# DLRM tower: embedding gathers, pairwise dot products and a three-layer MLP

A Trainium2 kernel in raw Bass, and a series of changes to it. Each change is traced through the code, then its result is given.

The kernel treats the batch in `TILES` tiles of 128 rows; for each, the gpsimd queue gathers 27 embedding rows per sample, and tensor transposes them in seven groups through `ps_t`. Scalar and vector split each group, and the tables' first-layer weights, into a high and a low part in `emb_x`, `w_hi` and `w_lo`, so that three matmuls per table accumulate layer 1 in one of the two `ps_acc` banks. Sixteen gram units per tile rotate over three `ps_gram` banks, and scalar and vector take their blocks in turn; vector packs the pair sums with the dense context and a column of ones into `cols`. Tensor transposes `cols` in three chunks through `ps_late` (in the last tile through `ps_gram`), and the late steps of tile t - 1 (column chunks, ReLU, layer 2) run during tile t; layer 3 of tile t - 2 follows in tile t, and the last tile finishes what is left. All order between the engines comes from counted semaphores.

## The inputs

The reference program's inputs, by name, type and shape:

~~~text
dense_ctx: float32 [2048, 16]
ids: int32 [2048, 27]
tbl_0: float32 [1000, 128]
tbl_1: float32 [12500, 128]
tbl_2: float32 [1250, 128]
tbl_3: float32 [125000, 128]
tbl_4: float32 [12500, 128]
tbl_5: float32 [1000, 128]
tbl_6: float32 [1000, 128]
tbl_7: float32 [12500, 128]
tbl_8: float32 [1250, 128]
tbl_9: float32 [12500, 128]
tbl_10: float32 [1250, 128]
tbl_11: float32 [12500, 128]
tbl_12: float32 [12500, 128]
tbl_13: float32 [12500, 128]
tbl_14: float32 [1250, 128]
tbl_15: float32 [1000, 128]
tbl_16: float32 [12500, 128]
tbl_17: float32 [12500, 128]
tbl_18: float32 [1000, 128]
tbl_19: float32 [1000, 128]
tbl_20: float32 [1000, 128]
tbl_21: float32 [1000, 128]
tbl_22: float32 [1000, 128]
tbl_23: float32 [1000, 128]
tbl_24: float32 [1000, 128]
tbl_25: float32 [1000, 128]
tbl_26: float32 [1000, 128]
W_top1: float32 [3823, 512]
b_top1: float32 [512]
W_top2: float32 [512, 256]
b_top2: float32 [256]
W_top3: float32 [256, 1]
~~~

## The kernel

This version passes the check below.

~~~python
import concourse.bass as bass
from concourse import mybir
from contextlib import ExitStack
def dlrm_tower_kernel(nc, dense_ctx, ids, tables, w_top1, b_top1, w_top2, b_top2, w_top3, out):
    fp32 = mybir.dt.float32
    fp32r = mybir.dt.float32r
    i32 = mybir.dt.int32
    ALU = mybir.AluOpType
    ACT = mybir.ActivationFunctionType
    P = 128
    BATCH, NF = ids.shape
    D = tables[0].shape[1]
    NCTX = dense_ctx.shape[1]
    K1, H1 = w_top1.shape
    H2 = w_top2.shape[1]
    TILES = BATCH // P
    NPAIR = NF * (NF - 1) // 2
    NCOL = NPAIR + NCTX + 1
    assert D == P and K1 == NF * D + NCOL - 1 and H1 == 512 and BATCH % P == 0
    GF = 4
    GROUPS = [list(range(f, min(f + GF, NF))) for f in range(0, NF, GF)]
    NG = len(GROUPS)
    COL_CHUNKS = [(c, min(P, NCOL - c)) for c in range(0, NCOL, P)]
    NCC = len(COL_CHUNKS)
    FULL = NCOL // P
    REST = NCOL - FULL * P
    CHUNK_ENDS = [max(f for f in range(NF) if f * (NF - 1) - f * (f - 1) // 2 < (n + 1) * P)
                  for n in range(FULL)]
    K2 = H1 // P
    PER = H1 // H2
    STAGES = 6
    Q = 32
    NJ = P // Q
    GE = NF + 1
    XW = 2 * GE
    QB = 2
    UNITS = Q // QB
    BANKS = 3
    ctx = ExitStack()
    with ctx:
        def sb(name, shape, dt=fp32):
            return ctx.enter_context(nc.sbuf_tensor(name, shape, dt))
        def ps(name, shape):
            return ctx.enter_context(nc.psum_tensor(name, shape, fp32))
        def sem(name):
            return ctx.enter_context(nc.semaphore(name))
        w_hi = sb("w_hi", [P, NF, H1], fp32r)
        w_lo = sb("w_lo", [P, NF, H1], fp32r)
        w_cols = sb("w_cols", [P, NCC, H1])
        w_2 = sb("w_2", [P, K2, H2])
        emb_x = sb("emb_x", [P, 2, P, Q], fp32r)
        emb = sb("emb", [P, NF * D])
        g_buf = sb("g_buf", [P, 2 * Q * XW])
        gram = sb("gram", [P, NF, NF])
        cols = sb("cols", [P, NCOL])
        ctx_rows = sb("ctx_rows", [P, TILES, NCTX])
        cols_t = sb("cols_t", [P, NCC * P])
        h1 = sb("h1", [P, H1])
        h1_t = sb("h1_t", [P, H1])
        h2 = sb("h2", [P, H2])
        b2_rows = sb("b2_rows", [P, H2])
        w3_rows = sb("w3_rows", [P, H2])
        ident = sb("ident", [P, P])
        idx = sb("idx", [P, TILES, NF], i32)
        idx_first = sb("idx_first", [P, NF], i32)
        y = sb("y", [P, TILES])
        g_raw = g_buf[:, 0:Q * XW].rearrange("p (q n) -> p q n", n=XW)
        g_turned = g_buf[:, Q * XW:2 * Q * XW].rearrange("p (n f) -> p n f", f=Q)
        stage = g_buf[:, 0:STAGES * H1].rearrange("p (s n) -> p s n", s=STAGES)
        ps_t = ps("ps_t", [P, 2, GF * P])
        ps_acc = ps("ps_acc", [P, 2, H1])
        ps_gram = ps("ps_gram", [P, BANKS, 512])
        ps_late = ps("ps_late", [P, 512])
        s_ids = sem("s_ids")
        s_ids_first = sem("s_ids_first")
        s_ctx = sem("s_ctx")
        s_const = sem("s_const")
        s_w_raw = [sem(f"s_w_raw{s}") for s in range(STAGES)]
        s_w_late = sem("s_w_late")
        s_gather = [sem(f"s_gather{g}") for g in range(NG)]
        s_zero = sem("s_zero")
        s_ident = sem("s_ident")
        s_pads = sem("s_pads")
        s_ones = sem("s_ones")
        s_w_hi = sem("s_w_hi")
        s_w_lo = sem("s_w_lo")
        s_pe_t = sem("s_pe_t")
        s_emb_hi = sem("s_emb_hi")
        s_emb_lo = sem("s_emb_lo")
        s_emb_mm = sem("s_emb_mm")
        s_gram = sem("s_gram")
        s_act_raw = sem("s_act_raw")
        s_dve_raw = sem("s_dve_raw")
        s_turned = sem("s_turned")
        s_sum = sem("s_sum")
        s_cols = sem("s_cols")
        s_cols_t = sem("s_cols_t")
        s_cols_out = sem("s_cols_out")
        s_acc = sem("s_acc")
        s_h1 = sem("s_h1")
        s_h1_t = sem("s_h1_t")
        s_h1_out = sem("s_h1_out")
        s_l2 = sem("s_l2")
        s_h2 = sem("s_h2")
        s_y = sem("s_y")
        s_stored = sem("s_stored")
        def emb_part(part, f):
            return emb_x[:, part, :, f]
        def group_part(part, g):
            return emb_x[:, part, :, GROUPS[g][0]:GROUPS[g][-1] + 1]
        def turned_bank(n, g):
            return ps_t[:, n % 2, 0:GF * P].rearrange("p (b f) -> p b f", f=GF)[:, :, 0:len(GROUPS[g])]
        def gram_weights(q):
            return emb_x[:, 0, NJ * q:NJ * (q + 1), :].rearrange("p j f -> p (j f)")
        def gram_stream(q):
            return emb_x[:, :, NJ * q:NJ * (q + 1), 0:GE].rearrange("p x j f -> p j x f")
        def raw_blocks(t, j, k):
            rows = slice(j * Q, (j + 1) * Q)
            bank = (UNITS * t + k) % BANKS
            source = ps_gram[rows, bank, 0:QB * NJ * XW].rearrange("p (q n) -> p q n", q=QB)
            return g_raw[rows, k * QB:(k + 1) * QB, :], source[:, :, j * XW:(j + 1) * XW]
        block = ctx.enter_context(nc.Block())
        @block.sync
        def _(sp):
            def load_weights(c):
                s = c % STAGES
                if c >= STAGES:
                    sp.wait_ge(s_w_lo, c - STAGES + 1)
                sp.dma_start(stage[:, s, :], w_top1[c * P:(c + 1) * P, :]).then_inc(s_w_raw[s], 16)
            sp.dma_start(idx_first[:, :], ids.rearrange("(p t) f -> p t f", t=TILES)[:, 0, :]
                         ).then_inc(s_ids_first, 16)
            for c in range(NF):
                load_weights(c)
                if c == GROUPS[0][-1]:
                    sp.dma_start(idx[:, :, :].rearrange("p t f -> p (t f)"),
                                 ids.rearrange("(p t) f -> p (t f)", t=TILES)).then_inc(s_ids, 16)
            sp.dma_start(w_cols[:, 0:FULL, :], w_top1[NF * D:(NF + FULL) * D, :].rearrange(
                "(c p) n -> p c n", p=P)).then_inc(s_w_late, 16)
            sp.dma_start(w_cols[0:REST - 1, FULL, :], w_top1[(NF + FULL) * D:K1, :]
                         ).then_inc(s_w_late, 16)
            sp.dma_start(w_cols[REST - 1:REST, FULL, :], b_top1.rearrange("(o n) -> o n", o=1)
                         ).then_inc(s_w_late, 16)
            sp.dma_start(w_2[:, :, :], w_top2.rearrange("(k p) n -> p k n", p=P)
                         ).then_inc(s_w_late, 16)
            rows = dense_ctx.rearrange("(q j t) c -> j q (t c)", j=NJ, t=TILES)
            for j in range(NJ):
                sp.dma_start(ctx_rows[j * Q:(j + 1) * Q, :, :].rearrange("p t c -> p (t c)"),
                             rows[j, :, :]).then_inc(s_ctx, 16)
            sp.wait_ge(s_y, TILES)
            sp.dma_start(out.rearrange("(p t) o -> p (t o)", t=TILES),
                         y[:, :]).then_inc(s_stored, 16)
            sp.wait_ge(s_stored, 16)
        @block.gpsimd
        def _(pool):
            pool.memset(ident[:, :], 0.0).then_inc(s_zero, 1)
            pool.wait_ge(s_zero, 1)
            pool.affine_select(out=ident[:, :], in_=ident[:, :], compare_op=ALU.not_equal, fill=1.0,
                               base=0, pattern=[[-1, P]], channel_multiplier=1).then_inc(s_ident, 1)
            pool.wait_ge(s_ids_first, 16)
            for t in range(TILES):
                if t == 1:
                    pool.wait_ge(s_ids, 16)
                for g in range(NG):
                    if t > 0:
                        pool.wait_ge(s_pe_t, NG * (t - 1) + g + 1)
                    for f in GROUPS[g]:
                        rows = idx_first[:, f:f + 1] if t == 0 else idx[:, t, f:f + 1]
                        pool.indirect_dma_start(
                            out=emb[:, f * D:(f + 1) * D], out_offset=None, in_=tables[f],
                            in_offset=bass.IndirectOffsetOnAxis(ap=rows, axis=0)
                        ).then_inc(s_gather[g], 16)
        @block.tensor
        def _(pe):
            def turn_group(t, g):
                n = NG * t + g
                pe.wait_ge(s_gather[g], (t + 1) * 16 * len(GROUPS[g]))
                if n >= 2:
                    pe.wait_ge(s_emb_lo, n - 1)
                for i, f in enumerate(GROUPS[g]):
                    last = pe.transpose(turned_bank(n, g)[:, :, i], emb[:, f * D:(f + 1) * D],
                                        ident[:, :])
                last.then_inc(s_pe_t, 1)
            def multiply(t, f):
                g = f // GF
                if f == 0 and t >= 2:
                    pe.wait_ge(s_h1, t - 1)
                if f == GROUPS[g][0]:
                    pe.wait_ge(s_emb_lo, NG * t + g + 1)
                    if t == 0:
                        pe.wait_ge(s_w_lo, GROUPS[g][-1] + 1)
                acc = ps_acc[:, t % 2, :]
                pe.matmul(acc, emb_part(0, f), w_hi[:, f, :], start=(f == 0), stop=False)
                pe.matmul(acc, emb_part(0, f), w_lo[:, f, :], start=False, stop=False)
                last = pe.matmul(acc, emb_part(1, f), w_hi[:, f, :], start=False, stop=False)
                if f == GROUPS[g][-1]:
                    last.then_inc(s_emb_mm, 1)
            def multiply_group(t, g):
                for f in GROUPS[g]:
                    multiply(t, f)
            def gram_unit(t, k):
                if k == 0:
                    pe.wait_ge(s_emb_lo, NG * t + NG)
                    if t == 0:
                        pe.wait_ge(s_pads, 1)
                n = UNITS * t + k
                if n >= BANKS:
                    m = n - BANKS
                    if m % 2 == 0:
                        pe.wait_ge(s_act_raw, m // 2 + 1)
                    else:
                        pe.wait_ge(s_dve_raw, m // 2 + 1)
                for i in range(QB):
                    q = k * QB + i
                    last = pe.matmul(
                        ps_gram[:, n % BANKS, i * NJ * XW:(i + 1) * NJ * XW],
                        gram_weights(q), gram_stream(q), start=True, stop=True)
                last.then_inc(s_gram, 1)
            def turn_chunk(n, out):
                c, k = COL_CHUNKS[n]
                turned = out[0:k, :].rearrange("p (q j) -> p j q", j=NJ)
                return pe.transpose(turned, cols[:, c:c + k], ident[:, :])
            def multiply_chunk(t, n):
                k = COL_CHUNKS[n][1]
                return pe.matmul(ps_acc[:, t % 2, :], cols_t[0:k, n * P:(n + 1) * P],
                                 w_cols[0:k, n, :], start=False, stop=(n == NCC - 1))
            def turn_columns(t):
                pe.wait_ge(s_cols, t + 1)
                if t > 0:
                    pe.wait_ge(s_h2, t)
                if t == 0:
                    pe.wait_ge(s_ones, 1)
                for n in range(NCC):
                    last = turn_chunk(n, ps_late[:, n * P:(n + 1) * P])
                last.then_inc(s_cols_t, 1)
            def turn_last_chunk(t, n):
                pe.wait_ge(s_cols, t + 1 + n)
                turn_chunk(n, ps_gram[:, n, 0:P]).then_inc(s_cols_t, 1)
            def multiply_columns(t):
                pe.wait_ge(s_cols_out, t + 1)
                if t == 0:
                    pe.wait_ge(s_w_late, 64)
                for n in range(NCC):
                    last = multiply_chunk(t, n)
                last.then_inc(s_acc, 1)
            def multiply_last_chunk(t, n):
                pe.wait_ge(s_cols_out, t + 1 + n)
                last = multiply_chunk(t, n)
                if n == NCC - 1:
                    last.then_inc(s_acc, 1)
            def turn_h1(t):
                pe.wait_ge(s_h1, t + 1)
                for k in range(K2):
                    last = pe.transpose(ps_late[:, k * P:(k + 1) * P], h1[:, k * P:(k + 1) * P],
                                        ident[:, :])
                last.then_inc(s_h1_t, 1)
            def layer_2(t):
                pe.wait_ge(s_h1_out, t + 1)
                for k in range(K2):
                    last = pe.matmul(ps_late[:, 0:H2], h1_t[:, k * P:(k + 1) * P], w_2[:, k, :],
                                     start=(k == 0), stop=(k == K2 - 1))
                last.then_inc(s_l2, 1)
            BEFORE_UNIT = [2, 0, 0, 2, 0, 0, 2, 0, 0, 2, 0, 0, 0, 0, 1, 0]
            assert len(BEFORE_UNIT) == UNITS and sum(BEFORE_UNIT) <= NF - 4 * GF
            pe.wait_ge(s_ident, 1)
            turn_group(0, 0)
            turn_group(0, 1)
            for t in range(TILES - 1):
                multiply_group(t, 0)
                turn_group(t, 2)
                multiply_group(t, 1)
                turn_group(t, 3)
                multiply_group(t, 2)
                if t > 0:
                    turn_columns(t - 1)
                turn_group(t, 4)
                if t > 0:
                    multiply_columns(t - 1)
                multiply_group(t, 3)
                turn_group(t, 5)
                if t > 0:
                    turn_h1(t - 1)
                turn_group(t, 6)
                f = 4 * GF
                for k in range(UNITS):
                    for _ in range(BEFORE_UNIT[k]):
                        multiply(t, f)
                        f += 1
                    gram_unit(t, k)
                    if k in (8, 12):
                        turn_group(t + 1, (k - 8) // 4)
                if t > 0:
                    layer_2(t - 1)
                while f < NF:
                    multiply(t, f)
                    f += 1
            t = TILES - 1
            todo = list(range(NF))
            def multiply_next(count):
                for _ in range(count):
                    multiply(t, todo.pop(0))
            turn_group(t, 2)
            multiply_next(4)
            turn_group(t, 3)
            multiply_next(3)
            turn_group(t, 4)
            multiply_next(2)
            turn_columns(t - 1)
            turn_group(t, 5)
            multiply_columns(t - 1)
            multiply_next(2)
            turn_h1(t - 1)
            turn_group(t, 6)
            layer_2(t - 1)
            for k in range(UNITS):
                if k in (3, 6, 9):
                    multiply_next(2)
                gram_unit(t, k)
            multiply_next(len(todo))
            pe.wait_ge(s_h2, t)
            turn_last_chunk(t, 0)
            turn_last_chunk(t, 1)
            multiply_last_chunk(t, 0)
            multiply_last_chunk(t, 1)
            turn_last_chunk(t, 2)
            multiply_last_chunk(t, 2)
            turn_h1(t)
            layer_2(t)
        @block.scalar
        def _(act):
            def split_weights(c):
                act.wait_ge(s_w_raw[c % STAGES], 16 * (c // STAGES + 1))
                act.activation(w_hi[:, c, :], stage[:, c % STAGES, :],
                               ACT.Copy).then_inc(s_w_hi, 1)
            def split_group(t, g):
                n = NG * t + g
                act.wait_ge(s_pe_t, n + 1)
                if t > 0:
                    act.wait_ge(s_emb_mm, n - NG + 1)
                    act.wait_ge(s_gram, UNITS * t)
                act.activation(group_part(0, g), turned_bank(n, g),
                               ACT.Copy).then_inc(s_emb_hi, 1)
            def take_columns(t):
                act.wait_ge(s_cols_t, t + 1)
                if t > 0:
                    act.wait_ge(s_acc, t)
                act.activation(cols_t[:, 0:FULL * P], ps_late[:, 0:FULL * P], ACT.Copy)
                act.activation(cols_t[0:REST, FULL * P:NCC * P], ps_late[0:REST, FULL * P:NCC * P],
                               ACT.Copy).then_inc(s_cols_out, 1)
            def take_last_columns(t):
                act.wait_ge(s_acc, t)
                for n, (c, k) in enumerate(COL_CHUNKS):
                    act.wait_ge(s_cols_t, t + 1 + n)
                    act.activation(cols_t[0:k, n * P:(n + 1) * P], ps_gram[0:k, n, 0:P],
                                   ACT.Copy).then_inc(s_cols_out, 1)
            def relu_h1(t):
                act.wait_ge(s_acc, t + 1)
                if t > 0:
                    act.wait_ge(s_h1_t, t)
                act.activation(h1[:, :], ps_acc[:, t % 2, :], ACT.Relu).then_inc(s_h1, 1)
            def take_h1(t):
                act.wait_ge(s_h1_t, t + 1)
                if t > 0:
                    act.wait_ge(s_l2, t)
                act.activation(h1_t[:, :], ps_late[:, :], ACT.Copy).then_inc(s_h1_out, 1)
            def take_blocks(t, k):
                act.wait_ge(s_gram, UNITS * t + k + 1)
                if k == 0:
                    if t == 0:
                        act.wait_ge(s_w_lo, NF)
                    else:
                        act.wait_ge(s_turned, t)
                for j in range(NJ):
                    target, source = raw_blocks(t, j, k)
                    last = act.activation(target, source, ACT.Copy)
                last.then_inc(s_act_raw, 1)
            act.dma_start(b2_rows[:, :], b_top2.partition_broadcast(P)).then_inc(s_const, 16)
            act.dma_start(w3_rows[:, :],
                          w_top3.rearrange("k o -> (k o)").partition_broadcast(P)
                          ).then_inc(s_const, 16)
            for t in range(TILES - 1):
                for g in range(NG):
                    if t == 0:
                        for c in GROUPS[g]:
                            split_weights(c)
                    split_group(t, g)
                    if t > 0 and g == 3:
                        take_columns(t - 1)
                    if t > 0 and g == 4:
                        relu_h1(t - 1)
                    if t > 0 and g == 5:
                        take_h1(t - 1)
                for k in range(0, UNITS, 2):
                    take_blocks(t, k)
            t = TILES - 1
            for g in range(5):
                split_group(t, g)
            take_columns(t - 1)
            split_group(t, 5)
            relu_h1(t - 1)
            split_group(t, 6)
            take_h1(t - 1)
            for k in range(0, UNITS, 2):
                take_blocks(t, k)
            take_last_columns(t)
            relu_h1(t)
            take_h1(t)
        @block.vector
        def _(dve):
            def split_weights(c):
                dve.wait_ge(s_w_hi, c + 1)
                dve.tensor_tensor(w_lo[:, c, :], stage[:, c % STAGES, :],
                                  w_hi[:, c, :].bitcast(fp32),
                                  ALU.subtract).then_inc(s_w_lo, 1)
            def split_group(t, g):
                n = NG * t + g
                dve.wait_ge(s_emb_hi, n + 1)
                dve.tensor_tensor(group_part(1, g), turned_bank(n, g),
                                  group_part(0, g).bitcast(fp32),
                                  ALU.subtract).then_inc(s_emb_lo, 1)
            def take_blocks(t, k):
                dve.wait_ge(s_gram, UNITS * t + k + 1)
                if t == 0 and k == 1:
                    dve.wait_ge(s_w_lo, NF)
                for j in range(NJ):
                    target, source = raw_blocks(t, j, k)
                    last = dve.tensor_copy(target, source)
                last.then_inc(s_dve_raw, 1)
            def turn_blocks(t):
                dve.wait_ge(s_act_raw, UNITS // 2 * (t + 1))
                dve.wait_ge(s_dve_raw, UNITS // 2 * (t + 1))
                dve.transpose(g_turned.rearrange("p n f -> p (n f)"),
                              g_raw.rearrange("p q n -> p n q")).then_inc(s_turned, 1)
            def add_parts(t):
                dve.wait_ge(s_turned, t + 1)
                dve.tensor_tensor(gram[:, :, :], g_turned[:, 0:NF, 0:NF],
                                  g_turned[:, GE:GE + NF, 0:NF], ALU.add).then_inc(s_sum, 1)
            def pack_pairs(t, f_from, f_to):
                if f_from == 0:
                    dve.wait_ge(s_sum, t + 1)
                    if t == 0:
                        dve.wait_ge(s_ctx, 16 * NJ)
                    else:
                        dve.wait_ge(s_cols_t, t)
                    dve.tensor_copy(cols[:, NPAIR:NPAIR + NCTX], ctx_rows[:, t, :])
                for f in range(f_from, f_to):
                    c = f * (NF - 1) - f * (f - 1) // 2
                    last = dve.tensor_tensor(cols[:, c:c + NF - 1 - f], gram[:, f + 1:NF, f],
                                             g_turned[:, GE + f, f + 1:NF], ALU.add)
                    if f == NF - 2 or t == TILES - 1 and f in CHUNK_ENDS:
                        last.then_inc(s_cols, 1)
            def layer_3(t):
                if t == 0:
                    dve.wait_ge(s_const, 32)
                dve.wait_ge(s_l2, t + 1)
                dve.tensor_tensor(h2[:, :], ps_late[:, 0:H2], b2_rows[:, :],
                                  ALU.add).then_inc(s_h2, 1)
                dve.wait_ge(s_h2, t + 1)
                dve.scalar_tensor_tensor(out=h2[:, :], in0=h2[:, :], scalar=0.0,
                                         in1=w3_rows[:, :], op0=ALU.max, op1=ALU.mult,
                                         accum_out=y[:, t:t + 1]).then_inc(s_y, 1)
            dve.memset(emb_x[:, :, :, NF:Q].bitcast(fp32), 0.0).then_inc(s_pads, 1)
            dve.memset(cols[:, NCOL - 1:NCOL], 1.0).then_inc(s_ones, 1)
            for t in range(TILES - 1):
                for g in range(NG):
                    if t == 0:
                        for c in GROUPS[g]:
                            split_weights(c)
                    split_group(t, g)
                    if t > 0:
                        if g == 0:
                            turn_blocks(t - 1)
                        if g == 1:
                            add_parts(t - 1)
                            pack_pairs(t - 1, 0, 10)
                        if g == 2:
                            pack_pairs(t - 1, 10, NF - 1)
                            if t > 1:
                                layer_3(t - 2)
                for k in range(1, UNITS, 2):
                    take_blocks(t, k)
            t = TILES - 1
            split_group(t, 0)
            split_group(t, 1)
            turn_blocks(t - 1)
            split_group(t, 2)
            layer_3(t - 2)
            add_parts(t - 1)
            split_group(t, 3)
            pack_pairs(t - 1, 0, NF - 1)
            split_group(t, 4)
            split_group(t, 5)
            split_group(t, 6)
            layer_3(t - 1)
            for k in range(1, UNITS, 2):
                take_blocks(t, k)
            turn_blocks(t)
            add_parts(t)
            pack_pairs(t, 0, NF - 1)
            layer_3(t)
N_TABLES = 27
_INS = (["dense_ctx", "ids"] + [f"tbl_{i}" for i in range(N_TABLES)]
        + ["W_top1", "b_top1", "W_top2", "b_top2", "W_top3"])
def kernel(**inputs):
    import numpy as np
    import concourse.bacc as bacc
    from concourse.bass_utils import run_bass_kernel_spmd
    nc = bacc.Bacc("TRN2", target_bir_lowering=False, num_devices=1)
    arrays, aps = {}, {}
    for name in _INS:
        a = np.ascontiguousarray(inputs[name])
        arrays[f"in_{name}"] = a
        aps[name] = nc.dram_tensor(f"in_{name}", a.shape, mybir.dt.from_np(a.dtype),
                                   kind="ExternalInput").ap()
    batch = inputs["ids"].shape[0]
    out = nc.dram_tensor("out", (batch, 1), mybir.dt.float32, kind="ExternalOutput").ap()
    dlrm_tower_kernel(nc, aps["dense_ctx"], aps["ids"], [aps[f"tbl_{i}"] for i in range(N_TABLES)],
                      aps["W_top1"], aps["b_top1"], aps["W_top2"], aps["b_top2"], aps["W_top3"], out)
    r = run_bass_kernel_spmd(nc, [arrays], core_ids=[0])
    return r.results[0]["out"]
~~~

## The check

Each version is built for the chip and then run in the instruction-level simulator with its race detector on. The run must end, and the outputs must be finite and agree with the reference within bounds. A version can fail by a data race (a PSUM bank conflict among them), a semaphore race, a deadlock, NaN or inf, wrong values, a read of memory that it has not written, or a refusal by the build. The simulator fills memory that was never written with NaN and refuses most reads of bytes that still belong to an earlier tile.

## Change 1, to the kernel above

~~~diff
--- before.py
+++ after.py
@@ -156,18 +156,15 @@
             pool.wait_ge(s_zero, 1)
             pool.affine_select(out=ident[:, :], in_=ident[:, :], compare_op=ALU.not_equal, fill=1.0,
                                base=0, pattern=[[-1, P]], channel_multiplier=1).then_inc(s_ident, 1)
-            pool.wait_ge(s_ids_first, 16)
+            pool.wait_ge(s_ids, 16)
             for t in range(TILES):
-                if t == 1:
-                    pool.wait_ge(s_ids, 16)
                 for g in range(NG):
                     if t > 0:
                         pool.wait_ge(s_pe_t, NG * (t - 1) + g + 1)
                     for f in GROUPS[g]:
-                        rows = idx_first[:, f:f + 1] if t == 0 else idx[:, t, f:f + 1]
                         pool.indirect_dma_start(
                             out=emb[:, f * D:(f + 1) * D], out_offset=None, in_=tables[f],
-                            in_offset=bass.IndirectOffsetOnAxis(ap=rows, axis=0)
+                            in_offset=bass.IndirectOffsetOnAxis(ap=idx[:, t, f:f + 1], axis=0)
                         ).then_inc(s_gather[g], 16)
         @block.tensor
         def _(pe):
~~~

The gpsimd queue now waits once on `s_ids` before its first gather and takes the row numbers of every tile, the first included, from `idx`, leaving `idx_first` loaded but unread. Two things are to be checked: whether the load of `idx` on the sync queue completes without depending on any gather, and whether `idx[:, 0, f:f + 1]` holds the rows that `idx_first` supplied.

On the sync queue the load into `idx` stands under `if c == GROUPS[0][-1]:`, so only the load of `idx_first` and `load_weights(0)` to `load_weights(3)` precede it. The wait `sp.wait_ge(s_w_lo, c - STAGES + 1)` applies from `c` = 6 on. Loads from `c` = 10 on do hang on gathers, because vector splits weight 4 only after `split_group(0, 0)`, but they come after the `idx` load. That load is therefore issued without any wait and adds 16 to `s_ids`. The Trainium skill's page "DMA: Bandwidth & Descriptors" states that the full 16 means all data has landed, so `pool.wait_ge(s_ids, 16)` passes with `idx` complete.

The pattern `"(p t) f -> p (t f)"` puts row `p * TILES + t` of `ids` at `idx[p, t, :]`, which for t = 0 is row `p * TILES`. `idx_first` was cut by `"(p t) f -> p t f"` with `[:, 0, :]`, which is also row `p * TILES`. The gathers of the first tile take the same row numbers, and the one wait stands ahead of the whole loop on the queue.

Verdict: it passes the check.

Result: the version passed the check.

## Change 2, on top of change 1

~~~diff
--- before.py
+++ after.py
@@ -127,13 +127,10 @@
                 if c >= STAGES:
                     sp.wait_ge(s_w_lo, c - STAGES + 1)
                 sp.dma_start(stage[:, s, :], w_top1[c * P:(c + 1) * P, :]).then_inc(s_w_raw[s], 16)
-            sp.dma_start(idx_first[:, :], ids.rearrange("(p t) f -> p t f", t=TILES)[:, 0, :]
-                         ).then_inc(s_ids_first, 16)
+            sp.dma_start(idx[:, :, :].rearrange("p t f -> p (t f)"),
+                         ids.rearrange("(p t) f -> p (t f)", t=TILES)).then_inc(s_ids, 16)
             for c in range(NF):
                 load_weights(c)
-                if c == GROUPS[0][-1]:
-                    sp.dma_start(idx[:, :, :].rearrange("p t f -> p (t f)"),
-                                 ids.rearrange("(p t) f -> p (t f)", t=TILES)).then_inc(s_ids, 16)
             sp.dma_start(w_cols[:, 0:FULL, :], w_top1[NF * D:(NF + FULL) * D, :].rearrange(
                 "(c p) n -> p c n", p=P)).then_inc(s_w_late, 16)
             sp.dma_start(w_cols[0:REST - 1, FULL, :], w_top1[(NF + FULL) * D:K1, :]
@@ -162,9 +159,10 @@
                     if t > 0:
                         pool.wait_ge(s_pe_t, NG * (t - 1) + g + 1)
                     for f in GROUPS[g]:
+                        rows = idx_first[:, f:f + 1] if t == 0 else idx[:, t, f:f + 1]
                         pool.indirect_dma_start(
                             out=emb[:, f * D:(f + 1) * D], out_offset=None, in_=tables[f],
-                            in_offset=bass.IndirectOffsetOnAxis(ap=idx[:, t, f:f + 1], axis=0)
+                            in_offset=bass.IndirectOffsetOnAxis(ap=rows, axis=0)
                         ).then_inc(s_gather[g], 16)
         @block.tensor
         def _(pe):
@@ -389,15 +387,16 @@
                 for k in range(0, UNITS, 2):
                     take_blocks(t, k)
             t = TILES - 1
-            for g in range(5):
+            for g in range(NG):
                 split_group(t, g)
-            take_columns(t - 1)
-            split_group(t, 5)
-            relu_h1(t - 1)
-            split_group(t, 6)
-            take_h1(t - 1)
             for k in range(0, UNITS, 2):
                 take_blocks(t, k)
+                if k == 4:
+                    take_columns(t - 1)
+                if k == 8:
+                    relu_h1(t - 1)
+                if k == 12:
+                    take_h1(t - 1)
             take_last_columns(t)
             relu_h1(t)
             take_h1(t)
@@ -481,15 +480,16 @@
             turn_blocks(t - 1)
             split_group(t, 2)
             layer_3(t - 2)
+            split_group(t, 3)
             add_parts(t - 1)
-            split_group(t, 3)
-            pack_pairs(t - 1, 0, NF - 1)
             split_group(t, 4)
+            pack_pairs(t - 1, 0, 10)
             split_group(t, 5)
+            pack_pairs(t - 1, 10, NF - 1)
             split_group(t, 6)
-            layer_3(t - 1)
             for k in range(1, UNITS, 2):
                 take_blocks(t, k)
+            layer_3(t - 1)
             turn_blocks(t)
             add_parts(t)
             pack_pairs(t, 0, NF - 1)
~~~

The load of `idx` replaces that of `idx_first`, the first tile's gathers take their rows from `idx_first`, and the last tile's scalar and vector work is reordered. Two things are to be checked: whether `idx_first` is written before the gathers read it, and whether scalar's `split_group(t, 6)` can finish before `take_columns(t - 1)` raises the `s_cols_out` that `multiply_columns(t - 1)` awaits.

For t = 0 the gathers take `rows = idx_first[:, f:f + 1]`. The diff removes the sync queue's `sp.dma_start(idx_first[:, :], ...` and puts a load into `idx` in its place. The wait ahead of the gathers is `pool.wait_ge(s_ids, 16)`, which counts that load of `idx`. When the first gather of table 0 is issued, `idx_first` is still as `sb("idx_first", [P, NF], i32)` allocated it. The gather reads memory that was never written and is refused.

The second place holds a further fault. With t = `TILES - 1`, scalar's `split_group(t, 6)` waits for `turn_group(t, 6)`. On tensor that stands behind `multiply_columns(t - 1)`, which waits for `s_cols_out` to reach t. Earlier tiles have given t - 1; the missing increment is `take_columns(t - 1)`, now behind `split_group(t, 6)` on scalar. Tensor would stop even earlier, at `turn_columns(t - 1)`, because vector's `pack_pairs(t - 1, 10, NF - 1)` now stands behind `split_group(t, 5)`, which needs the `turn_group(t, 5)` that follows `turn_columns(t - 1)`. These circles close only in the last tile, so the unwritten `idx_first` in the first tile is met first.

Verdict: it reads memory that it has not written, or goes out of bounds.

Result: the version read memory that it had not written, or went out of bounds.

~~~text
RuntimeError: Attempt to read data for sbuf tensor idx_first (id: 24) accessed memory that's uninitialized
~~~

## Change 3, on top of change 1

~~~diff
--- before.py
+++ after.py
@@ -72,7 +72,6 @@
         ps_gram = ps("ps_gram", [P, BANKS, 512])
         ps_late = ps("ps_late", [P, 512])
         s_ids = sem("s_ids")
-        s_ids_first = sem("s_ids_first")
         s_ctx = sem("s_ctx")
         s_const = sem("s_const")
         s_w_raw = [sem(f"s_w_raw{s}") for s in range(STAGES)]
@@ -127,13 +126,10 @@
                 if c >= STAGES:
                     sp.wait_ge(s_w_lo, c - STAGES + 1)
                 sp.dma_start(stage[:, s, :], w_top1[c * P:(c + 1) * P, :]).then_inc(s_w_raw[s], 16)
-            sp.dma_start(idx_first[:, :], ids.rearrange("(p t) f -> p t f", t=TILES)[:, 0, :]
-                         ).then_inc(s_ids_first, 16)
+            sp.dma_start(idx[:, :, :].rearrange("p t f -> p (t f)"),
+                         ids.rearrange("(p t) f -> p (t f)", t=TILES)).then_inc(s_ids, 16)
             for c in range(NF):
                 load_weights(c)
-                if c == GROUPS[0][-1]:
-                    sp.dma_start(idx[:, :, :].rearrange("p t f -> p (t f)"),
-                                 ids.rearrange("(p t) f -> p (t f)", t=TILES)).then_inc(s_ids, 16)
             sp.dma_start(w_cols[:, 0:FULL, :], w_top1[NF * D:(NF + FULL) * D, :].rearrange(
                 "(c p) n -> p c n", p=P)).then_inc(s_w_late, 16)
             sp.dma_start(w_cols[0:REST - 1, FULL, :], w_top1[(NF + FULL) * D:K1, :]
@@ -229,9 +225,11 @@
                 for n in range(NCC):
                     last = turn_chunk(n, ps_late[:, n * P:(n + 1) * P])
                 last.then_inc(s_cols_t, 1)
-            def turn_last_chunk(t, n):
-                pe.wait_ge(s_cols, t + 1 + n)
-                turn_chunk(n, ps_gram[:, n, 0:P]).then_inc(s_cols_t, 1)
+            def turn_last_columns(t):
+                pe.wait_ge(s_h2, t)
+                for n in range(NCC):
+                    pe.wait_ge(s_cols, t + 1 + n)
+                    turn_chunk(n, ps_gram[:, n, 0:P]).then_inc(s_cols_t, 1)
             def multiply_columns(t):
                 pe.wait_ge(s_cols_out, t + 1)
                 if t == 0:
@@ -239,11 +237,11 @@
                 for n in range(NCC):
                     last = multiply_chunk(t, n)
                 last.then_inc(s_acc, 1)
-            def multiply_last_chunk(t, n):
-                pe.wait_ge(s_cols_out, t + 1 + n)
-                last = multiply_chunk(t, n)
-                if n == NCC - 1:
-                    last.then_inc(s_acc, 1)
+            def multiply_last_columns(t):
+                for n in range(NCC):
+                    pe.wait_ge(s_cols_out, t + 1 + n)
+                    last = multiply_chunk(t, n)
+                last.then_inc(s_acc, 1)
             def turn_h1(t):
                 pe.wait_ge(s_h1, t + 1)
                 for k in range(K2):
@@ -256,8 +254,8 @@
                     last = pe.matmul(ps_late[:, 0:H2], h1_t[:, k * P:(k + 1) * P], w_2[:, k, :],
                                      start=(k == 0), stop=(k == K2 - 1))
                 last.then_inc(s_l2, 1)
-            BEFORE_UNIT = [2, 0, 0, 2, 0, 0, 2, 0, 0, 2, 0, 0, 0, 0, 1, 0]
-            assert len(BEFORE_UNIT) == UNITS and sum(BEFORE_UNIT) <= NF - 4 * GF
+            BEFORE_UNIT = [2, 1, 1, 0, 1, 1, 0, 1, 1, 0, 1, 1, 0, 1, 0, 0]
+            assert len(BEFORE_UNIT) == UNITS and sum(BEFORE_UNIT) == NF - 4 * GF
             pe.wait_ge(s_ident, 1)
             turn_group(0, 0)
             turn_group(0, 1)
@@ -287,39 +285,29 @@
                         turn_group(t + 1, (k - 8) // 4)
                 if t > 0:
                     layer_2(t - 1)
-                while f < NF:
-                    multiply(t, f)
-                    f += 1
             t = TILES - 1
             todo = list(range(NF))
             def multiply_next(count):
                 for _ in range(count):
                     multiply(t, todo.pop(0))
-            turn_group(t, 2)
-            multiply_next(4)
-            turn_group(t, 3)
-            multiply_next(3)
-            turn_group(t, 4)
-            multiply_next(2)
-            turn_columns(t - 1)
-            turn_group(t, 5)
-            multiply_columns(t - 1)
-            multiply_next(2)
-            turn_h1(t - 1)
-            turn_group(t, 6)
-            layer_2(t - 1)
+            for g, count in ((2, 4), (3, 2), (4, 2), (5, 1), (6, 1)):
+                turn_group(t, g)
+                multiply_next(count)
             for k in range(UNITS):
-                if k in (3, 6, 9):
-                    multiply_next(2)
+                if k == 2:
+                    turn_columns(t - 1)
+                if k == 6:
+                    multiply_columns(t - 1)
+                if k == 10:
+                    turn_h1(t - 1)
+                if k == 14:
+                    layer_2(t - 1)
+                if k in (3, 5, 8, 9, 12, 13):
+                    multiply_next(1)
                 gram_unit(t, k)
             multiply_next(len(todo))
-            pe.wait_ge(s_h2, t)
-            turn_last_chunk(t, 0)
-            turn_last_chunk(t, 1)
-            multiply_last_chunk(t, 0)
-            multiply_last_chunk(t, 1)
-            turn_last_chunk(t, 2)
-            multiply_last_chunk(t, 2)
+            turn_last_columns(t)
+            multiply_last_columns(t)
             turn_h1(t)
             layer_2(t)
         @block.scalar
@@ -389,15 +377,16 @@
                 for k in range(0, UNITS, 2):
                     take_blocks(t, k)
             t = TILES - 1
-            for g in range(5):
+            for g in range(NG):
                 split_group(t, g)
-            take_columns(t - 1)
-            split_group(t, 5)
-            relu_h1(t - 1)
-            split_group(t, 6)
-            take_h1(t - 1)
             for k in range(0, UNITS, 2):
                 take_blocks(t, k)
+                if k == 4:
+                    take_columns(t - 1)
+                if k == 8:
+                    relu_h1(t - 1)
+                if k == 12:
+                    take_h1(t - 1)
             take_last_columns(t)
             relu_h1(t)
             take_h1(t)
@@ -481,15 +470,16 @@
             turn_blocks(t - 1)
             split_group(t, 2)
             layer_3(t - 2)
+            split_group(t, 3)
             add_parts(t - 1)
-            split_group(t, 3)
-            pack_pairs(t - 1, 0, NF - 1)
             split_group(t, 4)
+            pack_pairs(t - 1, 0, 10)
             split_group(t, 5)
+            pack_pairs(t - 1, 10, NF - 1)
             split_group(t, 6)
-            layer_3(t - 1)
             for k in range(1, UNITS, 2):
                 take_blocks(t, k)
+            layer_3(t - 1)
             turn_blocks(t)
             add_parts(t)
             pack_pairs(t, 0, NF - 1)
~~~

All row numbers are loaded into `idx` first, `BEFORE_UNIT` places every remaining `multiply` between gram units, and the last tile's work is reordered on three engines. Two things are to be checked: whether the last tile's waits among tensor, scalar and vector form no cycle, and whether `BEFORE_UNIT` issues `multiply` exactly once for each `f` from `4 * GF` to `NF - 1`.

Take t = `TILES - 1`. Vector runs `pack_pairs(t - 1, 10, NF - 1)` before `split_group(t, 6)`, and gram unit 0 waits for that split, so `turn_columns(t - 1)` at `k == 2` finds `s_cols` raised. `multiply_columns` at 6 needs `take_columns`, behind `take_blocks(t, 4)`, which needs unit 4. `turn_h1` at 10 needs scalar's block 8, and `layer_2` at 14 needs block 12; both units are already issued. Unit k reuses the bank of unit k - 3, so its block wait also points backwards. Vector's `layer_3(t - 1)` follows its blocks and finds `s_l2` raised. `turn_last_columns` waits for `s_cols` at t + 1, t + 2 and t + 3, raised at f = 5, 12 and 25. These come after `turn_blocks(t)`, which waited for every block read of `ps_gram`. Every wait points back to work already reachable, so no circle forms.

`BEFORE_UNIT` sums to 11, and `NF - 4 * GF` is 27 - 16 = 11. `f` starts at 16 and rises by one per call, so 16 to 26 are each multiplied once.

Verdict: it passes the check.

Result: the version passed the check.

## Change 4, on top of change 3

~~~diff
--- before.py
+++ after.py
@@ -62,7 +62,6 @@
         w3_rows = sb("w3_rows", [P, H2])
         ident = sb("ident", [P, P])
         idx = sb("idx", [P, TILES, NF], i32)
-        idx_first = sb("idx_first", [P, NF], i32)
         y = sb("y", [P, TILES])
         g_raw = g_buf[:, 0:Q * XW].rearrange("p (q n) -> p q n", n=XW)
         g_turned = g_buf[:, Q * XW:2 * Q * XW].rearrange("p (n f) -> p n f", f=Q)
@@ -208,9 +207,9 @@
                         ps_gram[:, n % BANKS, i * NJ * XW:(i + 1) * NJ * XW],
                         gram_weights(q), gram_stream(q), start=True, stop=True)
                 last.then_inc(s_gram, 1)
-            def turn_chunk(n, out):
+            def turn_chunk(n):
                 c, k = COL_CHUNKS[n]
-                turned = out[0:k, :].rearrange("p (q j) -> p j q", j=NJ)
+                turned = ps_late[0:k, n * P:(n + 1) * P].rearrange("p (q j) -> p j q", j=NJ)
                 return pe.transpose(turned, cols[:, c:c + k], ident[:, :])
             def multiply_chunk(t, n):
                 k = COL_CHUNKS[n][1]
@@ -223,13 +222,13 @@
                 if t == 0:
                     pe.wait_ge(s_ones, 1)
                 for n in range(NCC):
-                    last = turn_chunk(n, ps_late[:, n * P:(n + 1) * P])
+                    last = turn_chunk(n)
                 last.then_inc(s_cols_t, 1)
             def turn_last_columns(t):
                 pe.wait_ge(s_h2, t)
                 for n in range(NCC):
                     pe.wait_ge(s_cols, t + 1 + n)
-                    turn_chunk(n, ps_gram[:, n, 0:P]).then_inc(s_cols_t, 1)
+                    turn_chunk(n).then_inc(s_cols_t, 1)
             def multiply_columns(t):
                 pe.wait_ge(s_cols_out, t + 1)
                 if t == 0:
@@ -335,7 +334,7 @@
                 act.wait_ge(s_acc, t)
                 for n, (c, k) in enumerate(COL_CHUNKS):
                     act.wait_ge(s_cols_t, t + 1 + n)
-                    act.activation(cols_t[0:k, n * P:(n + 1) * P], ps_gram[0:k, n, 0:P],
+                    act.activation(cols_t[0:k, n * P:(n + 1) * P], ps_late[0:k, n * P:(n + 1) * P],
                                    ACT.Copy).then_inc(s_cols_out, 1)
             def relu_h1(t):
                 act.wait_ge(s_acc, t + 1)
~~~

The last tile's column chunks are transposed into slices of `ps_late` and copied from there, in place of separate `ps_gram` banks, and `idx_first` is dropped. Two things are to be checked: whether the `s_h2` wait frees `ps_late` before `turn_last_columns` writes it, and whether transposes of later chunks stay clear of `take_last_columns` reading earlier chunks of that bank.

Take t = `TILES - 1`. `layer_2(t - 1)` leaves its sums in `ps_late`, and vector's `layer_3(t - 1)` reads them in the `tensor_tensor` that raises `s_h2` to t. `turn_last_columns` starts with `pe.wait_ge(s_h2, t)`, so that read is over. Scalar's earlier copy in `take_h1(t - 1)` preceded `layer_2(t - 1)` through `s_h1_out`. The first place holds.

`ps_late` is 512 fp32 per partition, one bank of 2 KiB, and the three chunks lie in columns 0 to 383 of it. The transpose of chunk 0 raises `s_cols_t` to t + 1, and scalar then copies chunk 0 on partitions 0 to 127. Tensor goes on to chunks 1 and 2, held only by `s_cols` at t + 2 and t + 3, which vector raises. Nothing makes chunk 2's transpose wait for the copy of chunk 0, or the copy for that transpose. The Trainium skill's page "PSUM — Partial Sum Buffer" states that two engines on one bank and quadrant collide, even in disjoint columns. Chunk 0's read and chunk 2's write race in that bank.

Verdict: it fails with a data race.

Result: the version failed with a data race.

~~~text
PsumBankConflict: PSUM bank conflict (core 0): Activation READ(ps_late) and the earlier PE WRITE(ps_late) both use PSUM bank 7, partitions 0-31, and nothing orders them: the earlier instruction is PE instruction #2453 and engine Activation is only synchronized with PE instructions through #2451. Two engines may not access one 2048-byte PSUM bank within the same 32-partition quadrant at the same time, reads included and whether or not their bytes overlap (here partitions 0-111 on PE and 0-127 on Activation): the bank is one single-ported RAM per partition and the hardware does not arbitrate. On trn2 the NEFF runs to completion and NRT reports TRAINIUM_NC_ERROR_TYPE_PSUM_COLLISION (NRT_EXEC_COMPLETED_WITH_ERR, code 1004), a colliding read can return corrupted data and a colliding Activation or DVE write is mostly dropped; measured for every pairing of a PE write, an Activation read or write and a DVE read or write in one block, clean across quadrants and across banks. Order the two with a semaphore wait, or put them on different banks. (neuron-cc's scheduler fences such pairs, in a pass concourse does not run; Tile serializes the accesses to each PSUM bank.)
[cut]
~~~
